# A change to a kernel

A Trainium2 kernel in raw Bass. Each change is traced through the code before it is run; then its result is given, and at the end why.

## The inputs

The reference program's inputs, by name, type and shape:

~~~text
L0_attn_x: float32 [2, 1024, 128]
L0_attn_miu_x: float32 [1, 1, 128]
L0_attn_lambda_: float32 [5, 1, 1, 128]
L0_attn_A_lora: float32 [128, 160]
L0_attn_B_lora: float32 [5, 32, 128]
L0_attn_td_miu: float32 [1, 1, 128]
L0_attn_td_A: float32 [128, 64]
L0_attn_td_B: float32 [64, 128]
L0_attn_u: float32 [2, 64]
L0_attn_Wr: float32 [128, 128]
L0_attn_Wk: float32 [128, 128]
L0_attn_Wv: float32 [128, 128]
L0_attn_Wg: float32 [128, 128]
L0_attn_Wo: float32 [128, 128]
L0_attn_gn_gamma: float32 [128]
L0_attn_gn_beta: float32 [128]
L0_ffn_router_w: float32 [128, 16]
L0_ffn_w1: float32 [16, 128, 256]
L0_ffn_b1: float32 [16, 256]
L0_ffn_w2: float32 [16, 256, 128]
L0_ffn_b2: float32 [16, 128]
L0_c: float32 [2, 128]
L0_wmod: float32 [128, 768]
L1_attn_Wq: float32 [128, 512]
L1_attn_Wk: float32 [128, 512]
L1_attn_Wv: float32 [128, 512]
L1_attn_Wo: float32 [512, 128]
L1_ffn_gate_w: float32 [8, 128]
L1_ffn_w1: float32 [8, 128, 704]
L1_ffn_w2: float32 [8, 704, 128]
L1_ffn_w3: float32 [8, 128, 704]
L1_c: float32 [2, 128]
L1_wmod: float32 [128, 768]
~~~

## The kernel

This version passes the check below. Parts that the changes do not touch are left out, as marked.

~~~python
from contextlib import ExitStack
import numpy as np
import concourse.bass as bass
from concourse import mybir
F32 = mybir.dt.float32
I32 = mybir.dt.int32
U32 = mybir.dt.uint32
ALU = mybir.AluOpType
ACT = mybir.ActivationFunctionType
AX = mybir.AxisListType
P = 128
BATCH, SEQ, C = 2, 1024, 128
CHUNKS = SEQ // P
TILES = BATCH * CHUNKS
LN_EPS = 1e-5
RW_HEADS, RW_DIM = 2, 64
LORA = 32
MIXES = 5
TD_RANK = 64
LEAF = 32
GN_EPS = 1e-5 * RW_HEADS
LEVELS = 7
E0, F0 = 16, 256
EXTRA0 = (BATCH * SEQ - 1) // P
OVER0 = E0 * P
# ... lines 26 to 31 stand in the diff
GROUPS = HL_HEADS * HL_DIM // P
HPG = P // HL_DIM
GAMMA = 0.99
E1, E1_LIVE, F1 = 8, 4, 704
FULL1 = F1 // P
# ... lines 37 to 42 left out
WIDE1 = (UNITS1 - E1_LIVE) // 2 - EARLY1
NARROW1 = UNITS1 + E1_LIVE - 1 - 2 * (WIDE1 + EARLY1)
TABLE1 = WIDE1 + NARROW1
TILES1 = EARLY1 + TABLE1
ALL1 = TILES1 + E1_LIVE
SLOTS1 = E1_LIVE * CAP1 + -(-NARROW1 // 2) * T1
PAY = C + 4
MAIN1 = FULL1 * P
EXPERT1 = 2 * F1 + (FULL1 + 1) * C
def shape_constants():
# ... lines 53 to 55 left out
    parts["ident"] = (row == col)
# ... lines 57 to 74 left out
    parts["pair"] = 2 * (row + SEQ * np.repeat(np.arange(BATCH), 2) - P) + np.tile(np.arange(2), BATCH)
# ... lines 76 to 82 left out
CONST_AT, _ = shape_constants()
CONST_COLS = max(b for _, b in CONST_AT.values())
def bass_adaln_stack(nc, t, out):
    ctx = ExitStack()
    with ctx:
        def sb(name, shape, dt=F32):
            return ctx.enter_context(nc.sbuf_tensor(name, shape, dt))
        def sem(name):
            return ctx.enter_context(nc.semaphore(name))
        const = sb("const", [P, CONST_COLS])
        def cst(name):
            a, b = CONST_AT[name]
            return const[:, a:b]
# ... lines 96 to 102 left out
        bank = [quad[:, i, :] for i in range(4)]
        bank.append(None)
        pair = ctx.enter_context(nc.psum_tensor("pair", [P, 1024], F32))
        bank[4] = ctx.enter_context(nc.psum_tensor("bank6", [P, 512], F32))
# ... lines 107 to 109 left out
        s_w1 = sem("s_w1")
# ... lines 111 to 114 left out
        t["moe1_w"] = nc.dram_tensor("moe1_w", (E1_LIVE, P, EXPERT1), F32, kind="Internal").ap()
        t["moe0_slots"] = nc.dram_tensor("moe0_slots", (SLOTS, PAY0), F32, kind="Internal").ap()
        s_w2 = sem("s_w2")
        mv0 = sb("mv0", [P, TILES, 2])
        rstd0 = sb("rstd0", [P, TILES])
        h_pay = sb("h_pay", [P, TILES, PAY0])
        h_all = h_pay[:, :, 0:C]
        router = sb("router", [P, E0])
        s_router = sem("s_router")
        gate = sb("g_gate", [P, E1_LIVE])
        gate_rows = sb("g_gate_rows", [P, E1_LIVE, C])
        s_gate = sem("s_gate1")
        yt = sb("e_yt", [P, TILES, C])
        weight = sb("router_weight", [P, TILES])
        slot0 = sb("slot_of_token", [P, TILES], U32)
        s_back = [sem(f"s_back{c}") for c in range(CHUNKS)]
        mx0 = sb("r_mx", [P, TILES, 8])
        oh0 = sb("r_oh", [P, TILES, E0])
# ... lines 133 to 149 stand in the diff
def rwkv_parameters(t):
    return {
        "lamb": ([P, MIXES], t["lambda_cols"]),
        "miu": ([P, 1], t["miu_col"]),
# ... lines 154 to 161 left out
        "td_b": ([TD_RANK, C], t["L0_attn_td_B"]),
        "wT": ([P, 5, C], t["rwkv_wT"].rearrange("w k n -> k w n")),
    }
USED0 = {"lora": ("miu", "a_lora"), "mix": ("lamb", "b_pad", "b_last"), "project": ("td_a", "wT", "td_b", "td_miu"),
# ... lines 166 to 172 stand in the diff
        def sem(name):
            return nc.alloc_semaphore(name)
        cT = sb("cT", [P, 2, BATCH])
        eT = sb("eT", [P, 2, BATCH])
# ... lines 177 to 180 left out
        stats = sb("stats", [P, TILES, 6])
        shift0 = sb("minus_mean_rstd", [P, TILES])
        s_c, s_ident, s_const = sem("s_c"), sem("s_ident"), sem("s_const")
        s_wmod = [sem("s_wmod0"), sem("s_wmod1")]
        s_x0, s_x, s_w0 = sem("s_x0"), sem("s_x"), {n: sem("s_w0_" + n) for n in USED0}
        s_exp, s_silu, s_cols, s_colv = sem("s_exp"), sem("s_silu"), sem("s_cols"), sem("s_colv")
# ... lines 187 to 266 left out
        s_gate = sem("s_gate")
# ... lines 268 to 270 left out
        h_bc = h_all.rearrange("p (b c) n -> p b c n", b=BATCH)
# ... lines 272 to 275 left out
        idx = sb("r_idx", [P, TILES, 8], U32)
        lg = sb("r_lg", [P, TILES, E0])
        WIDEST = (BATCHES[0][1] - BATCHES[0][0]) * BATCH + 1
# ... lines 279 to 281 left out
        places = sb("r_places", [P, TILES, E0])
        slotf = sb("r_slotf", [P, TILES])
        new_i = sb("r_new_i", [P, E0], I32)
        new = sb("r_new", [P, len(BATCHES), E0 + 1])
# ... lines 286 to 288 left out
        to_over = sb("r_to_over", [P, E0])
        mx_bc = mx[:, :, :].rearrange("p (b c) n -> p b c n", b=BATCH)
        slot_bc = slot[:, :].rearrange("p (b c) -> p b c", b=BATCH)
        s_rxt, s_rht, s_rlog, s_rmx, s_ridx = sem("s_rxt"), sem("s_rht"), sem("s_rlog"), sem("s_rmx"), sem("s_ridx")
# ... lines 293 to 298 stand in the diff
        def halves(a, m):
            return a[:, :].rearrange("p (k h e) -> p k h e", h=2, e=1 << m)
        def per(a, m):
            return a[:, :].rearrange("p (k h) -> p k h", h=2)
# ... lines 303 to 306 left out
        def _(sp):
# ... lines 308 to 310 left out
            sp.dma_start(const[:, 0:2 * P], t["const"][:, 0:2 * P]).then_inc(s_ident, 16)
# ... lines 312 to 314 left out
            for b in range(BATCH):
                sp.dma_start(x_bc[:, b, 1:, :], x_rows[:, b, 1:, :]).then_inc(s_x, 16)
            sp.dma_start(const[:, 2 * P:], t["const"][:, 2 * P:]).then_inc(s_const, 16)
            sp.wait_ge(s_w0["project"], 16 * 4)
            sp.wait_ge(s_x, 16 * BATCH)
            sp.wait_ge(s_const, 16)
            sp.dma_start(router[:, :], t["L0_ffn_router_w"]).then_inc(s_router, 16)
            sp.dma_start(gate[:, :], t["gate_cols"]).then_inc(s_gate1, 16)
            for n in "qkv":
                sp.dma_start(W1[n][:, :], t["L1_attn_W" + n]).then_inc(s_w1, 16)
            turned_wo = t["L1_attn_Wo"].rearrange("(j p) n -> p j n", p=P)
            sp.dma_start(W1["o"][HL_DIM:P, :, :], turned_wo[0:P - HL_DIM]).then_inc(s_w1, 16)
            sp.dma_start(W1["o"][0:HL_DIM, :, :], turned_wo[P - HL_DIM:P]).then_inc(s_w1, 16)
# ... lines 328 to 333 left out
            for e in range(E1_LIVE):
# ... lines 335 to 338 left out
            sp.dma_start(staged[TAIL1:P, :, 2 * F1 + MAIN1:],
                         blank[TAIL1:P, 0:1, 0:C].to_broadcast([P - TAIL1, E1_LIVE, C])).then_inc(s_w2, 16)
            sp.dma_start(t["moe0_slots"][0:USED_ROWS, :].rearrange("(q p) n -> p q n", p=P),
                         blank[:, 0:1, 0:C].to_broadcast([P, USED_ROWS // P, C])).then_inc(s_slab, 16)
            sp.dma_start(wall[:, :, :], t["experts0"].rearrange("e p n -> p e n")).then_inc(s_wall, 16)
# ... lines 344 to 349 stand in the diff
            eng.wait_ge(s_gT, i + 1)
        def steps(eng, front, step, tail):
            front()
            step(0, 0, True, False)
# ... lines 354 to 360 left out
        def _(dve):
# ... lines 362 to 366 left out
            dve.wait_ge(s_exp, 1)
            dve.tensor_scalar(eT[:, :, :], eT[:, :, :], 1.0, None, ALU.add).then_inc(s_silu, 1)
            dve.wait_ge(s_silu, 1)
            dve.reciprocal(eT[:, :, :], eT[:, :, :]).then_inc(s_silu, 1)
# ... lines 371 to 427 left out
            def gate(n):
                dve.scalar_tensor_tensor(out=gT[:, :], in0=eg[:, :], scalar=1.0, in1=bank[0][:, N:2 * N], op0=ALU.add,
                                         op1=ALU.mult).then_inc(s_gate, 1)
            def front():
# ... lines 432 to 437 left out
                dve.wait_ge(s_x, 16 * BATCH)
# ... lines 439 to 496 left out
            def chosen(k, tiles):
                for c in tiles:
# ... lines 499 to 502 left out
                    dve.max(mx_bc[:, c % BATCH, c // BATCH, :], source(k, c)).then_inc(s_rmx, 1)
                for c in tiles:
                    dve.wait_ge(s_rmx, c + 1)
                    dve.max_index(idx[:, c, :], mx_bc[:, c % BATCH, c // BATCH, :], source(k, c)).then_inc(s_ridx, 1)
            def one_hot(k):
# ... lines 508 to 511 left out
                dve.tensor_tensor(oh[:, at, :], cst("iota16")[:, None, :].to_broadcast([P, count, E0]),
                                  idf[:, at, None].to_broadcast([P, count, E0]), ALU.is_equal).then_inc(s_roh, 1)
            def place_of(k):
# ... lines 515 to 520 left out
                dve.scalar_tensor_tensor(out=new_i[:, :], in0=ranked[:, count, :], scalar=float(P), in1=full_k[:, :],
                                         op0=ALU.add, op1=ALU.subtract).then_inc(s_place, 1)
                dve.tensor_tensor(beyond[:, here, :], ranked, full_k[:, None, :].to_broadcast([P, count + 1, E0]),
                                  ALU.is_ge).then_inc(s_place, 1)
                dve.wait_ge(s_place, k * 10 + 1)
                dve.tensor_scalar(new_i[:, :], new_i[:, :], 7, None, ALU.logical_shift_right).then_inc(s_place, 1)
                dve.wait_ge(s_place, k * 10 + 3)
                dve.tensor_copy(new[:, k, 1:], new_i[:, :]).then_inc(s_place, 1)
                dve.wait_ge(s_place, k * 10 + 4)
                dve.tensor_tensor_scan(ends[:, k, :], cst("ones")[:, 0:E0 + 1], new[:, k, :], 0.0, ALU.mult,
                                       ALU.add).then_inc(s_place, 1)
                dve.wait_ge(s_place, k * 10 + 5)
                dve.scalar_tensor_tensor(out=delta[:, :], in0=ends[:, k, 0:E0], scalar=float(P), in1=over_k[:, :],
                                         op0=ALU.mult, op1=ALU.add).then_inc(s_place, 1)
                dve.wait_ge(s_place, k * 10 + 6)
                dve.tensor_tensor(shift[:, here, :], beyond[:, here, :],
                                  delta[:, None, :].to_broadcast([P, count + 1, E0]), ALU.mult).then_inc(s_place, 1)
                dve.wait_ge(s_place, k * 10 + 7)
                dve.tensor_tensor(target[:, here, :], shift[:, here, :], ranked, ALU.add).then_inc(s_place, 1)
                dve.wait_ge(s_place, k * 10 + 8)
                dve.tensor_tensor(places[:, at, :], target[:, 0:count, :], oh[:, at, :], ALU.mult).then_inc(s_place, 1)
                dve.wait_ge(s_place, k * 10 + 9)
                dve.tensor_reduce(slotf[:, at], places[:, at, :], AX.X, ALU.add).then_inc(s_place, 1)
            def next_of(k):
# ... lines 545 to 548 left out
                dve.tensor_copy(new[:, k + 1, 0:1], ends[:, k, E0:]).then_inc(s_next, 1)
# ... lines 550 to 552 left out
                dve.tensor_scalar(to_over[:, :], full_at[:, :], -1.0, float(OVER0), ALU.mult, ALU.add).then_inc(s_next, 1)
# ... lines 554 to 556 left out
            def step(i, q, prepare, tail):
# ... lines 558 to 563 left out
                for m in lv:
# ... lines 565 to 570 left out
                    dve.tensor_tensor(halves(rl[m + 1], m)[:, :, 1], halves(rl[m], m)[:, :, 1],
                                      tp[:, :, 0:1].to_broadcast([P, N >> (m + 1), 1 << m]), ALU.mult).then_inc(s_r, 1)
# ... lines 573 to 604 left out
                for k in range(4):
                    rows = slice(k * LEAF, (k + 1) * LEAF)
                    dve.tensor_copy(att[rows, :, rows], leafs[rows, :, :]).then_inc(s_att, 1)
# ... lines 608 to 626 left out
                place_of(2)
                next_of(2)
            def route_last(n, q):
                chosen(3, range(14, 16))
                one_hot(3)
# ... lines 632 to 637 stand in the diff
            def difference(n):
                pool.wait_ge(s_ht, n * 2 + 2)
                pool.wait_ge(s_carry, n + 1)
                pool.tensor_tensor(dxa[:, :, :], hT[:, :, 0:P], hT[:, :, 1:], ALU.subtract).then_inc(s_dxa, 1)
# ... lines 642 to 645 left out
            def deviations(c0, c1):
                pool.wait_ge(s_var, BATCH * c1)
                count = 2 * ((FIRST, NEXT, REST).index((c0, c1)))
# ... lines 649 to 652 left out
            def shifts(c0, c1):
                done = 2 * ((FIRST, NEXT, REST).index((c0, c1)) - 1)
# ... lines 655 to 676 left out
            def gated_heads(n, q):
                pool.wait_ge(s_z, n + 1)
                pool.wait_ge(s_gate, n + 1)
# ... lines 680 to 692 left out
            def slots_of(k):
                a, b = BATCHES[k]
                pool.wait_ge(s_place, k * 10 + 10)
                pool.tensor_copy(slot_bc[:, :, a:b].rearrange("p b c -> p c b"), place_cb[:, a:b, :]).then_inc(s_slot, 1)
                if k == 0:
                    pool.wait_ge(s_slab, 16)
                pool.wait_ge(s_slot, k + 1)
            def send(tiles):
                for n in tiles:
                    c = n % BATCH * CHUNKS + n // BATCH
                    pool.indirect_dma_start(out=t["moe0_slots"], out_offset=bass.IndirectOffsetOnAxis(
                        ap=slot[:, c:c + 1], axis=0), in_=h_all[:, c, :], in_offset=None).then_inc(s_sent, 16)
            def step(i, q, prepare, tail):
# ... lines 706 to 728 left out
                if i == CHUNKS - 2:
                    slots_of(0)
                    send(range(0, 2))
                if i == CHUNKS - 1:
                    send(range(2, 6))
                if tail:
                    moe_deviation(i - 1, 1 - q)
            def send_first(n, q):
                send(range(6, 8))
            def send_second(n, q):
                slots_of(1)
                send(range(8, 9))
            def send_third(n, q):
                send(range(9, 10))
            def send_last(n, q):
                send(range(10, 12))
# ... lines 745 to 751 stand in the diff
        @block.scalar
        def _(act):
            sources = rwkv_parameters(t)
            def load(group):
# ... lines 756 to 760 left out
            act.activation(eT[:, :, :], cT[:, :, :], ACT.Exp, scale=-1.0).then_inc(s_exp, 1)
# ... lines 762 to 765 left out
            def modulate(n):
                act.wait_ge(s_xt, n + 1)
                act.wait_ge(s_carry, n + 1)
                for b in range(BATCH):
                    act.activation(hT[:, b, 1:], bank[1][:, b * P:(b + 1) * P], ACT.Identity,
                                   bias=mod_col[:, 0, 0, b:b + 1], scale=mod_col[:, 0, 1, b:b + 1]).then_inc(s_ht, 1)
            def norm(n):
                act.wait_ge(s_shift, 2 if n < NEXT[1] else 4)
                for b in range(BATCH):
                    c = n + b * CHUNKS
                    act.activation(xn[:, b, :], x_bc[:, b, n, :], ACT.Identity, bias=shift0[:, c:c + 1],
                                   scale=rstd[:, c:c + 1]).then_inc(s_xn, 1)
            def doubled(n, q, src, dst, plain):
                a, d = halves(src[q][0], 0), halves(dst, 0)
                act.activation(d[:, :, plain], a[:, :, plain], ACT.Copy).then_inc(s_diag, 1)
                act.activation(d[:, :, 1 - plain], a[:, :, 1 - plain], ACT.Copy, scale=bonus[:, 0:1]).then_inc(s_diag, 1)
            def lora_tanh(n):
                act.wait_ge(s_lora, n + 1)
                act.activation(lh[:, :], bank[1][:, 0:N], ACT.Tanh).then_inc(s_lh, 1)
                rows = slice(3 * LORA, 4 * LORA)
                act.activation(lh4[rows, :], bank[1][rows, N:2 * N], ACT.Tanh).then_inc(s_lh, 1)
# ... lines 787 to 789 left out
            def take_k_v(n, q):
                act.wait_ge(s_proj, n * 3 + 1)
                act.activation(kls[q][0][:, :], bank[2][:, 0:N], ACT.Copy).then_inc(s_evac, 1)
                act.activation(vs[q][:, :, :], bank[2][:, N:2 * N].rearrange("p (b n) -> p b n", b=BATCH),
                               ACT.Copy).then_inc(s_evac, 1)
            def take_decay_r_g(n, q):
# ... lines 796 to 798 left out
                act.activation(ew[:, :], bank[1][:, N:2 * N], ACT.Exp, bias=td_miu[:, 0:1]).then_inc(s_ew, 1)
                act.wait_ge(s_ew, n * 2 + 1)
                act.activation(tots[q][0][:, :], ew[:, :], ACT.Exp, scale=-1.0).then_inc(s_ew, 1)
                act.wait_ge(s_proj, n * 3 + 2)
                act.activation(rls[q][0][:, :], bank[3][:, 0:N], ACT.Copy).then_inc(s_evac, 1)
                act.wait_ge(s_proj, n * 3 + 3)
                act.activation(eg[:, :], bank[0][:, N:2 * N], ACT.Tanh, scale=0.5).then_inc(s_gT, 1)
# ... lines 806 to 813 left out
            def scale_heads(n, q):
                act.wait_ge(s_zt, n + 1)
                act.activation(zT[:, :, :], bank[4][:, N:2 * N].rearrange("p (b n) -> p b n", b=BATCH), ACT.Identity,
                               bias=beta[:, 0:1], scale=gamma[:, 0:1]).then_inc(s_z, 1)
            def take_logits(n):
                act.wait_ge(s_rlog, n + 1)
                act.activation(lg[:, n * BATCH:(n + 1) * BATCH, :],
                               bank[2][:, 256:256 + BATCH * E0].rearrange("p (b e) -> p b e", b=BATCH),
                               ACT.Copy).then_inc(s_rlg, 1)
            def take_h(n):
                act.wait_ge(s_rxt, n + 1)
                act.activation(hTr[:, :, :], bank[2][:, 0:N].rearrange("p (b n) -> p b n", b=BATCH),
                               ACT.Copy).then_inc(s_rht, 1)
            def step(i, q, prepare, tail):
                rl, kl = rls[q], kls[q]
                start(act, i)
                for m in lv:
# ... lines 831 to 834 left out
                    act.activation(halves(rl[m + 1], m)[:, :, 0], halves(rl[m], m)[:, :, 0],
                                   ACT.Copy).then_inc(s_rc, 1)
                    act.activation(halves(kl[m + 1], m)[:, :, 1], halves(kl[m], m)[:, :, 1],
                                   ACT.Copy).then_inc(s_rc, 1)
# ... lines 839 to 852 left out
                if prepare:
                    act.wait_ge(s_ktT, i + 1)
                    act.activation(ktm[:, :, :], bank[4][:, 0:N].rearrange("p (b n) -> p b n", b=BATCH),
                                   ACT.Copy).then_inc(s_ktm, 1)
                    decay_tanh(i + 1)
                    take_k_v(i + 1, 1 - q)
                scores = pair[:, :].rearrange("p (u n) -> p u n", u=4)
                act.wait_ge(s_leaf, i * 5 + 5)
                act.activation(att[0:64, :, 64:128], scores[0:64, :, 160:224], ACT.Copy).then_inc(s_off, 1)
                act.activation(att[0:32, :, 32:64], scores[0:32, :, 224:256], ACT.Copy).then_inc(s_off, 1)
                act.activation(att[64:96, :, 96:128], scores[64:96, :, 224:256], ACT.Copy).then_inc(s_off, 1)
                if prepare:
                    take_decay_r_g(i + 1, 1 - q)
                if i + 2 < CHUNKS:
                    norm(i + 2)
            def take_last_but_one(n, q):
                take_h(n - 1)
# ... lines 870 to 875 stand in the diff
                pe.wait_ge(s_wmod[layer], 16)
                for n in range(2):
                    at = layer * 4 + n * 2
                    last = pe.matmul(bank[3][:, at:at + 2], wmod[:, layer, n * C:(n + 1) * C], silu_c[:, layer, :],
                                     start=True, stop=True)
                last.then_inc(s_cols, 1)
            def rows(layer, parts, out):
                for k, part in enumerate(parts):
                    for b in range(BATCH):
                        at = (k * 2 + b) * C
                        last = pe.matmul(out[:, at:at + C], silu_c[:, layer, b:b + 1].to_broadcast([P, P]),
                                         wmod[:, layer, part * C:(part + 1) * C], start=True, stop=True)
                last.then_inc(s_rows, 1)
            def transpose_x(n):
                pe.wait_ge(s_xn, n * BATCH + BATCH)
                for b in range(BATCH):
                    last = pe.transpose(bank[1][:, b * P:(b + 1) * P], xn[:, b, :], cst("ident"))
# ... lines 893 to 898 left out
            def mix(n):
                pe.wait_ge(s_lh, n * 2 + 2)
                if not isinstance(n, int) or n:
                    pe.wait_ge(s_gate, n)
                for f in range(4):
                    rows = slice(f * LORA, (f + 1) * LORA)
                    pe.matmul(mixed(f), b_pad[rows, f, :], lh[rows, :], start=True, stop=True,
                              tile_position=(f * LORA, 0))
                rows = slice(3 * LORA, 4 * LORA)
# ... lines 908 to 947 left out
            def leaf_scores(slot, k_op, r_op):
                for u in range(4):
                    h, b = u // 2, u % 2
                    rows = slice(h * RW_DIM, (h + 1) * RW_DIM)
# ... lines 952 to 961 left out
            def keep_busy(count, of=4):
                for _ in range(count):
                    pe.matmul(bank[of][:, 0:N], cst("ident"), const[:, 0:N], start=True, stop=True)
# ... lines 965 to 984 left out
            def first_rows(k):
                out, first, count, wide = blocks(k)
                if k == 0:
                    pe.wait_ge(s_const, 16)
                    rows = cst("first16")
                else:
                    pe.wait_ge(s_place, k * 10 - 2)
                    rows = target[:, blocks(k - 1)[2], :]
# ... lines 993 to 1004 left out
            def step(i, q, prepare, tail):
# ... lines 1006 to 1036 left out
                if i == CHUNKS - 2:
                    pe.wait_ge(s_place, 8)
# ... lines 1039 to 1047 left out
                for b in range(BATCH):
                    for k in (0, 2):
                        s0 = b * P + k * LEAF
                        for h in range(RW_HEADS):
                            rows, at = slice(h * RW_DIM, (h + 1) * RW_DIM), (h * BATCH + b) * 256
# ... lines 1053 to 1055 left out
                for b in range(BATCH):
                    for h in range(RW_HEADS):
                        rows, at = slice(h * RW_DIM, (h + 1) * RW_DIM), (h * BATCH + b) * 256
# ... lines 1059 to 1098 left out
            def drain(n, q):
                transpose_h(n - 1)
                keep_busy(3, 3)
                first_rows(2)
                logits(n - 1)
                keep_busy(2, 3)
                ranks(2)
                transpose_heads(n, q)
                keep_busy(4, 3)
                output(n, q)
                keep_busy(3, 3)
                first_rows(3)
                keep_busy(5, 3)
                transpose_h(n)
# ... lines 1113 to 1125 stand in the diff
        def sem(name):
# ... lines 1127 to 1150 stand in the diff
        def down(k):
            return bank[k][:, 3 * P:4 * P]
        def weights(n):
            return wall[:, n, :] if n < E0 else wdyn[:, n - E0, :]
        @block.sync
        def _(sp):
            rows = t["moe0_slots"][0:USED_ROWS, :].rearrange("(e p) n -> p e n", p=P)
            def load_weights(d):
                e = sp.value_load(expert[0:1, d:d + 1], min_val=0, max_val=E0 - 1)
                sp.dma_start(wdyn[:, d, :], t["experts0"][bass.ds(e, 1), :, :].rearrange("e p n -> p (e n)"))\
                    .then_inc(s_wt[d], 16)
# ... lines 1162 to 1173 stand in the diff
                store(a, b)
        @block.gpsimd
        def _(pool):
            pool.wait_ge(s_out, 16 * len(STORES))
# ... lines 1178 to 1187 stand in the diff
                    act.activation(hid[n % DEPTH][:, f, :], bank[n % DEPTH][:, f * P:(f + 1) * P], ACT.Gelu,
# ... lines 1189 to 1208 stand in the diff
            def results(n):
                dve.wait_ge(e_down, n + 1)
                dve.tensor_copy(yg[:, n, :], down(n % DEPTH)).then_inc(e_y, 1)
            for n in range(-2, ALL + 3):
                if n + 2 < ALL:
                    inputs(n + 2)
                if n >= 3:
# ... lines 1216 to 1238 stand in the diff
                    pe.wait_ge(s_wall, 16)
                if n >= E0:
                    pe.wait_ge(s_wt[n - E0], 16)
                for f in range(2):
                    last = pe.matmul(bank[n % DEPTH][:, f * P:(f + 1) * P], weights(n)[:, f * P:(f + 1) * P],
                                     xgT[n % DEPTH][:, :], start=True, stop=True)
                last.then_inc(e_up, 1)
            def down_product(n):
                pe.wait_ge(e_gelu, 2 * n + 2)
                for f in range(2):
                    pe.matmul(down(n % DEPTH), hid[n % DEPTH][:, f, :], weights(n)[:, F0 + f * P:F0 + (f + 1) * P],
                              start=(f == 0), stop=False)
                pe.matmul(down(n % DEPTH), weights(n)[:, W0 - 1:W0].to_broadcast([P, P]), cst("ident"), start=False,
                          stop=True).then_inc(e_down, 1)
            for n in range(-2, ALL + 3):
                if n + 2 < ALL:
                    transpose(n + 2)
                if 0 <= n < ALL:
# ... lines 1257 to 1259 left out
            pe.wait_ge(e_y, ALL - 1)
            for _ in range(14):
                pe.matmul(bank[0][:, 0:2 * P], cst("ident"), const[:, 0:2 * P], start=True, stop=True)
def layer1_phase(nc, t, const, x_sb, x_bc, eps_pow, sbw, mod_col, mod_row, quad, bank, pair, cst, hT_all, W, s_w1, s_w2,
                 s_fill, gate_rows, yt, weight, slot0, s_back, wall, h_all, out):
    with ExitStack() as ctx:
        def sb(name, shape, dt=F32):
            return ctx.enter_context(nc.sbuf_tensor(name, shape, dt))
        def sem(name):
            return nc.alloc_semaphore(name)
# ... lines 1270 to 1292 left out
        s_gated, s_x = sem("h_s_gated"), sem("h_s_x")
        E = E1_LIVE
# ... lines 1295 to 1301 left out
        mx = sb("g_mx", [P, BATCH, 8])
# ... lines 1303 to 1321 left out
        ends = sb("g_ends", [1, E])
        step_of = sb("g_step_of", [1, E])
        le = sb("g_le", [1, TABLE1, E])
        ln = sb("g_ln", [1, TABLE1, E])
        te = sb("g_te", [1, TABLE1])
# ... lines 1327 to 1347 left out
        p_xn, p_turn, p_hT = sem("p_s_xn"), sem("p_s_turn"), sem("p_s_hT")
# ... lines 1349 to 1357 left out
        NT, NB = ALL1, 3
# ... lines 1359 to 1361 left out
        xg = [sb(f"f_xg{k}", [P, 2, PAY]) for k in range(NB)]
# ... lines 1363 to 1384 left out
        def live(i, k, d, last=UNITS):
# ... lines 1386 to 1413 left out
        def halves(n):
            return 1 if EARLY1 <= n < EARLY1 + 2 * NARROW1 and (n - EARLY1) % 2 else 2
        def before(n):
            return sum(halves(m) for m in range(n))
        def sent(q, n):
            return 16 * sum(halves(m) for m in range(n) if m % 2 == q)
        def entry(n):
            m = n - EARLY1
            return WIDE1 + m // 2 if halves(n) == 1 else m // 2 if m < 2 * NARROW1 else m - NARROW1
# ... lines 1423 to 1430 left out
        COUNT = (CHUNKS - 1, PER + 1)
        LATE = 3
        @block.tensor
        def _(pe):
# ... lines 1435 to 1446 stand in the diff
            pe.sem_inc(s_mask, 1)
# ... lines 1448 to 1453 stand in the diff
                b, j = q // GROUPS, q % GROUPS
                cols = slice(j * P, (j + 1) * P)
                hT = hT_all[:, b * CHUNKS + m, :]
                if j == 0:
                    pe.wait_ge(p_hT, m * BATCH + (b + 1))
                pe.wait_ge(s_qkv, (now + 3) * 2)
                if 0 <= i < CHUNKS - 1 and k in (5, 6):
                    pe.wait_ge(p_hT, (i + 1) * BATCH + k - 4)
                if enters(i, k):
                    enter(*enters(i, k))
# ... lines 1464 to 1467 left out
            def token_major(i, k):
# ... lines 1469 to 1474 left out
                if live(i, k, 1):
                    q = unit(i, k, 1)[1]
                    pe.wait_ge(s_qkv, (now + 3) * 2)
                    pe.transpose(token[:, 0:P], qk[q][:, 1, :], cst("ident"))
# ... lines 1479 to 1599 left out
            def turn(n):
# ... lines 1601 to 1605 left out
                for k in range(halves(n)):
                    rows = xg[n % NB][:, k, 0:C] if n < TILES1 else pays[(CHUNKS - 1) % 2][:, k, 0, 0:C]
# ... lines 1608 to 1655 left out
        def _(act):
            act.sem_inc(s_x, BATCH)
            def enter(c, b):
                act.wait_ge(p_turn, c * BATCH + b + 1)
                act.activation(hT_all[:, b * CHUNKS + c, :], entering(c, b), ACT.Identity, bias=mod_col[:, 1, 0, b:b + 1],
                               scale=mod_col[:, 1, 1, b:b + 1]).then_inc(p_hT, 1)
            for b in range(BATCH):
                enter(0, b)
            def step(i, k):
# ... lines 1665 to 1674 left out
                if live(i, k, 2):
# ... lines 1676 to 1679 left out
                    act.activation(vt[q][:, :], proj[:, 2 * P:3 * P], ACT.Copy,
                                   scale=cst("decay_inv")[:, 0:1]).then_inc(s_qkv, 1)
                    if enters(i, k):
                        enter(*enters(i, k))
                if live(i, k, 1):
                    q = unit(i, k, 1)[1]
                    act.wait_ge(s_tok, filled(i, k))
                    act.activation(kqt[q][:, :, :], token[:, 0:2 * P].rearrange("p (k n) -> p k n", k=2), ACT.Copy,
                                   scale=GAMMA ** P).then_inc(s_kqt, 1)
                    act.activation(kg[q][:, 0, :], token[:, 0:P], ACT.Copy,
                                   scale=cst("decay_inv")[:, 0:1]).then_inc(s_kqt, 1)
# ... lines 1691 to 1694 left out
                if k % GROUPS == 2 and live(i, k, -3):
# ... lines 1696 to 1699 left out
                    act.activation(added[b][:, :], token[:, 3 * P:4 * P], ACT.Copy,
                                   scale=cst("decay_out")[:, 0:1]).then_inc(s_outc, 1)
# ... lines 1702 to 1736 left out
        def _(dve):
# ... lines 1738 to 1935 left out
                dve.tensor_tensor_scan(pair_ends[:, :], cst("ones")[0:1, 0:E], npair[:, :], 0.0, ALU.mult,
                                       ALU.add).then_inc(s_tab, 1)
# ... lines 1938 to 1947 left out
                dve.tensor_tensor_scan(ends[:, :], cst("ones")[0:1, 0:E], rest[:, :], 0.0, ALU.mult,
                                       ALU.add).then_inc(s_tab, 1)
# ... lines 1950 to 2040 left out
        def _(pool):
# ... lines 2042 to 2076 left out
            def send(m, b, k):
                pay, slot = pays[m % 2], slots_of[m % 2]
                pool.indirect_dma_start(out=t["moe1_slots"], out_offset=bass.IndirectOffsetOnAxis(
                    ap=slot[:, b * 2 + k:b * 2 + k + 1], axis=0), in_=pay[:, b, k, :], in_offset=None)\
                    .then_inc(r_sent[m % 2], 16)
# ... lines 2082 to 2085 left out
                pool.tensor_scalar(pays[q][:, :, :, C], cst("pair").rearrange("p (b k) -> p b k", b=BATCH),
                                   float(2 * P * (q - 1)), None, ALU.add).then_inc(s_gset, 1)
# ... lines 2088 to 2171 left out
        def _(sp):
# ... lines 2173 to 2185 left out
            def load(n):
                s = halves(n)
                rows, at = (full_row, n) if n < EARLY1 else (row_of, entry(n))
# ... lines 2189 to 2213 left out
            rows = out.rearrange("b (c p) n -> b p c n", p=P)
# ... lines 2215 to 2269 left out
~~~

## The check

Each version is built for the chip and then run in the instruction-level simulator with its race detector on. The run must end, and the outputs must be finite and agree with the reference within bounds. A version can fail by a data race, a semaphore race, a deadlock, NaN or inf, wrong values, a read of memory that it has not written, or a refusal by the build. The simulator fills memory that was never written with NaN and refuses most reads of bytes that still belong to an earlier tile.

## Change 1, to the kernel above

~~~diff
--- before.py
+++ after.py
@@ -26,6 +26,7 @@
 USED_ROWS = OVER0 + EXTRA0 * P
 SLOTS = USED_ROWS
 BATCHES = ((0, 4), (4, 6), (6, 7), (7, 8))
+STATIC0 = ((0, 2), (2, 4), (4, 8), (8, 12), (12, 16))
 W0 = 2 * F0 + 3
 PAY0 = C
 HL_HEADS, HL_DIM = 16, 32
@@ -133,17 +134,18 @@
         idf0 = sb("r_idf", [P, TILES])
         ends0 = sb("r_ends", [P, len(BATCHES), E0 + 1])
         s_sent0, s_wall = sem("r_s_sent"), sem("s_wall")
+        expert0 = sb("expert_of_tile", [1, EXTRA0], I32)
+        s_static = [sem(f"e_s_static{g}") for g in range(len(STATIC0))]
         W0T = {n: sb(n, shape) for n, (shape, _) in rwkv_parameters(t).items()}
         halves = [pair[:, 0:512], pair[:, 512:1024]]
         wall = sb("wall", [P, E0, W0])
         with nc.cleanup_on_exit():
             rwkv_phase(nc, t, const, x_sb, x_bc, eps_pow, mod_col, mod_row, bank, pair, cst, W0T, mv0, rstd0, W1, s_w1,
                        s_w2, sbw, h_all, blank, s_fill, router, s_router, gate, s_gate,
-                       wall, s_wall, mx0, oh0, idf0, ends0, slot0, s_sent0)
+                       wall, s_wall, mx0, oh0, idf0, ends0, slot0, s_sent0, gate_rows, yt, weight, expert0, s_static)
         with nc.sbuf_tensor("hT_all", [P, TILES, P], F32) as hT_all:
             with nc.cleanup_on_exit():
-                expert_phase(nc, t, const, bank + halves, cst, wall, s_wall, h_all, ends0, s_sent0, mx0,
-                             gate, gate_rows, s_gate, yt, weight, slot0, s_back)
+                expert_phase(nc, t, const, bank + halves, cst, wall, s_wall, yt, slot0, s_back, expert0, s_static)
                 layer1_phase(nc, t, const, x_sb, x_bc, eps_pow, sbw[:, 1], mod_col, mod_row, quad, bank, pair, cst,
                              hT_all, W1, s_w1, s_w2, s_fill, gate_rows, yt, weight, slot0, s_back, wall, h_all,
                              out)
@@ -166,7 +168,7 @@
          "heads": ("bonus", "gamma", "beta")}
 def rwkv_phase(nc, t, const, x_sb, x_bc, eps_pow, mod_col, mod_row, bank, pair, cst, W0T, mv, rstd, W1, s_w1, s_w2,
                sbw_all, h_all, blank, s_fill, router, s_router, gate, s_gate1, wall, s_wall, mx, oh, idf, ends,
-               slot, s_sent):
+               slot, s_sent, gate_rows, yt, weight, expert, s_static):
     with ExitStack() as ctx:
         def sb(name, shape, dt=F32):
             return ctx.enter_context(nc.sbuf_tensor(name, shape, dt))
@@ -293,6 +295,10 @@
         s_roh, s_rank, s_place, s_rlg, s_slot = sem("s_roh"), sem("s_rank"), sem("s_place"), sem("s_rlg"), sem("s_slot")
         s_slab, s_next = sem("s_slab"), sem("s_next")
         s_nst, s_nrstd, s_nmod = sem("s_nst"), sem("s_nrstd"), sem("s_nmod")
+        le = sb("r_le", [1, EXTRA0, len(BATCHES), E0])
+        te = sb("r_te", [1, EXTRA0])
+        gelu_in = sb("r_gelu", [P, 1])
+        s_step, s_exps, s_grow, s_pace = sem("r_s_step"), sem("r_s_exps"), sem("r_s_grow"), sem("r_s_pace")
         block = ctx.enter_context(nc.Block())
         flat = "p b n -> p (b n)"
         lv = [mm for mm in range(LEVELS)]
@@ -344,6 +350,10 @@
             slots = t["moe1_slots"].rearrange("(q k p) n -> k p q n", k=2, p=P)
             for k in range(2):
                 sp.dma_start(slots[k], blank[:, k:k + 1, :].to_broadcast([P, SLOTS1 // T1, PAY])).then_inc(s_fill, 16)
+            sp.wait_ge(s_sent, 16 * TILES)
+            static = t["moe0_slots"][0:OVER0, :].rearrange("(e p) n -> p e n", p=P)
+            for g, (a, b) in enumerate(STATIC0):
+                sp.dma_start(yt[:, a:b, :], static[:, a:b, :]).then_inc(s_static[g], 16)
         def start(eng, i):
             if not isinstance(i, int) or i:
                 eng.wait_ge(s_state, i * 2)
@@ -632,6 +642,21 @@
                 place_of(3)
             steps(dve, front, step, (statistics, last_but_one, normalise, place_last_but_one, output, moe_input,
                                      route_last))
+            dve.wait_ge(s_place, len(BATCHES) * 10)
+            for k in range(len(BATCHES)):
+                dve.tensor_tensor(le[:, :, k, :], ends[0:1, k, None, 1:].to_broadcast([1, EXTRA0, E0]),
+                                  cst("iota15")[0:1, :, None].to_broadcast([1, EXTRA0, E0]), ALU.is_le).then_inc(s_step, 1)
+            dve.wait_ge(s_step, len(BATCHES))
+            dve.tensor_reduce(te[:, :], le[:, :, :, :].rearrange("p d k e -> p d (k e)"), AX.X, ALU.add)\
+                .then_inc(s_step, 1)
+            dve.wait_ge(s_step, len(BATCHES) + 1)
+            dve.tensor_copy(expert[:, :], te[:, :]).then_inc(s_step, 1)
+            dve.wait_ge(s_step, len(BATCHES) + 2)
+            dve.tensor_scalar(expert[:, :], expert[:, :], E0 - 1, None, ALU.bitwise_and).then_inc(s_step, 1)
+            dve.wait_ge(s_exps, 1)
+            dve.tensor_scalar(weight[:, :], weight[:, :], 1.0, None, ALU.add).then_inc(s_exps, 1)
+            dve.wait_ge(s_exps, 2)
+            dve.reciprocal(weight[:, :], weight[:, :]).then_inc(s_exps, 1)
         @block.gpsimd
         def _(pool):
             pool.sem_inc(s_iter, 1)
@@ -745,7 +770,9 @@
                 slots_of(2)
                 send(range(12, 14))
                 slots_of(3)
-                send(range(14, 16))
+                for n in range(14, 16):
+                    send(range(n, n + 1))
+                    pool.sem_inc(s_pace, 1)
             steps(pool, front, step, (send_first, deviation, send_second, gated_heads, send_third, add, moe_deviation,
                                       send_last))
             pool.wait_ge(s_iter, CHUNKS + 1)
@@ -870,6 +897,11 @@
             def take_last(n, q):
                 take_h(n)
             steps(act, front, step, (take_last_but_one, scale_heads, take_last))
+            act.wait_ge(s_rmx, TILES)
+            act.activation(weight[:, :], mx[:, :, 0], ACT.Exp, scale=-1.0).then_inc(s_exps, 1)
+            act.wait_ge(s_grow, 1)
+            act.activation(gate_rows[:, :, :], pair[:, 0:E1_LIVE * C].rearrange("p (e n) -> p e n", e=E1_LIVE), ACT.Copy)
+            act.activation(gelu_in[:, :], cst("ones")[:, 0:1], ACT.Gelu)
         @block.tensor
         def _(pe):
             def columns(layer):
@@ -1113,13 +1145,23 @@
                 logits(n)
                 ranks(3)
             steps(pe, front, step, (drain,))
+            keep_busy(2, 3)
+            pe.wait_ge(s_gate1, 16)
+            for e in range(E1_LIVE):
+                last = pe.matmul(pair[:, e * C:(e + 1) * C], gate[:, e:e + 1].to_broadcast([P, P]), cst("ident"),
+                                 start=True, stop=True)
+            last.then_inc(s_grow, 1)
+            pe.wait_ge(s_slot, len(BATCHES))
+            keep_busy(4, 3)
+            for n in range(2):
+                pe.wait_ge(s_pace, n + 1)
+                keep_busy(3 - n, 3)
 def gather_results(pool, t, yt, slot, c, s_back):
     for b in range(BATCH):
         n = b * CHUNKS + c
         pool.indirect_dma_start(out=yt[:, n, :], out_offset=None, in_=t["moe0_slots"],
                                 in_offset=bass.IndirectOffsetOnAxis(ap=slot[:, n:n + 1], axis=0)).then_inc(s_back[c], 16)
-def expert_phase(nc, t, const, bank, cst, wall, s_wall, h_all, ends, s_sent, mx, gate,
-                 gate_rows, s_gate, yt, weight, slot, s_back):
+def expert_phase(nc, t, const, bank, cst, wall, s_wall, yt, slot, s_back, expert, s_static):
     with ExitStack() as ctx:
         def sb(name, shape, dt=F32):
             return ctx.enter_context(nc.sbuf_tensor(name, shape, dt))
@@ -1127,24 +1169,18 @@
             return nc.alloc_semaphore(name)
         ALL = E0 + EXTRA0
         DEPTH = len(bank)
-        LOADS = ((0, 2), (2, 4), (4, 8), (8, 12), (12, 16))
         OVER = ((0, 2), (2, 6), (6, 11), (11, EXTRA0))
         STORES = ((0, 4), (4, 8), (8, 12), (12, 16), (16, 20), (20, 24), (24, 28), (28, ALL))
-        le = sb("r_le", [1, EXTRA0, len(BATCHES), E0])
-        te = sb("r_te", [1, EXTRA0])
-        expert = sb("expert_of_tile", [1, EXTRA0], I32)
         wdyn = sb("e_w", [P, EXTRA0, W0])
-        xg = sb("e_xg", [P, ALL, C])
+        xg = sb("e_xg", [P, EXTRA0, C])
         xgT = [sb(f"e_xgT{k}", [P, P]) for k in range(DEPTH)]
         hid = [sb(f"e_hid{k}", [P, 2, P]) for k in range(DEPTH)]
         yg = sb("e_yg", [P, ALL, C])
-        s_step, s_tile, s_exp = sem("r_s_step"), sem("r_s_tile"), sem("r_s_exp")
-        s_x = [sem(f"e_s_x{g}") for g in range(len(LOADS) + len(OVER))]
+        s_x = [sem(f"e_s_x{g}") for g in range(len(OVER))]
         s_wt = [sem(f"e_s_wt{d}") for d in range(EXTRA0)]
         s_out = sem("e_s_out")
         e_xt, e_xc, e_up, e_gelu, e_down, e_y = (sem("e_s_xt"), sem("e_s_xc"), sem("e_s_up"), sem("e_s_gelu"),
                                                  sem("e_s_down"), sem("e_s_y"))
-        s_grow, s_growc = sem("e_s_grow"), sem("e_s_growc")
         block = ctx.enter_context(nc.Block())
         def tr(k):
             return bank[k][:, 2 * P:3 * P]
@@ -1162,12 +1198,8 @@
             def store(a, b):
                 sp.wait_ge(e_y, b)
                 sp.dma_start(rows[:, a:b, :], yg[:, a:b, :]).then_inc(s_out, 16)
-            sp.wait_ge(s_sent, 16 * TILES)
-            for g, (a, b) in enumerate(LOADS):
-                sp.dma_start(xg[:, a:b, :], rows[:, a:b, :]).then_inc(s_x[g], 16)
             for g, (a, b) in enumerate(OVER):
-                sp.dma_start(xg[:, E0 + a:E0 + b, :], rows[:, E0 + a:E0 + b, :]).then_inc(s_x[len(LOADS) + g], 16)
-            sp.wait_ge(s_tile, 1)
+                sp.dma_start(xg[:, a:b, :], rows[:, E0 + a:E0 + b, :]).then_inc(s_x[g], 16)
             for d in range(EXTRA0):
                 load_weights(d)
             for a, b in STORES:
@@ -1178,10 +1210,6 @@
             gather_results(pool, t, yt, slot, 0, s_back)
         @block.scalar
         def _(act):
-            act.wait_ge(s_grow, 1)
-            act.activation(gate_rows[:, :, :], bank[6][:, 0:E1_LIVE * C].rearrange("p (e n) -> p e n", e=E1_LIVE),
-                           ACT.Copy).then_inc(s_growc, 1)
-            act.activation(weight[:, :], mx[:, :, 0], ACT.Exp, scale=-1.0).then_inc(s_exp, 1)
             for n in range(ALL):
                 act.wait_ge(e_up, n + 1)
                 for f in range(2):
@@ -1189,20 +1217,6 @@
                                    bias=weights(n)[:, 2 * F0 + f:2 * F0 + f + 1]).then_inc(e_gelu, 1)
         @block.vector
         def _(dve):
-            for k in range(len(BATCHES)):
-                dve.tensor_tensor(le[:, :, k, :], ends[0:1, k, None, 1:].to_broadcast([1, EXTRA0, E0]),
-                                  cst("iota15")[0:1, :, None].to_broadcast([1, EXTRA0, E0]), ALU.is_le).then_inc(s_step, 1)
-            dve.wait_ge(s_step, len(BATCHES))
-            dve.tensor_reduce(te[:, :], le[:, :, :, :].rearrange("p d k e -> p d (k e)"), AX.X, ALU.add)\
-                .then_inc(s_step, 1)
-            dve.wait_ge(s_step, len(BATCHES) + 1)
-            dve.tensor_copy(expert[:, :], te[:, :]).then_inc(s_step, 1)
-            dve.wait_ge(s_step, len(BATCHES) + 2)
-            dve.tensor_scalar(expert[:, :], expert[:, :], E0 - 1, None, ALU.bitwise_and).then_inc(s_tile, 1)
-            dve.wait_ge(s_exp, 1)
-            dve.tensor_scalar(weight[:, :], weight[:, :], 1.0, None, ALU.add).then_inc(s_exp, 1)
-            dve.wait_ge(s_exp, 2)
-            dve.reciprocal(weight[:, :], weight[:, :]).then_inc(s_exp, 1)
             def inputs(n):
                 dve.wait_ge(e_xt, n + 1)
                 dve.tensor_copy(xgT[n % DEPTH][:, :], tr(n % DEPTH)).then_inc(e_xc, 1)
@@ -1216,23 +1230,15 @@
                     results(n - 3)
         @block.tensor
         def _(pe):
-            pe.wait_ge(s_gate, 16)
-            for e in range(E1_LIVE):
-                last = pe.matmul(bank[6][:, e * C:(e + 1) * C], gate[:, e:e + 1].to_broadcast([P, P]), cst("ident"),
-                                 start=True, stop=True)
-            last.then_inc(s_grow, 1)
-            for _ in range(3):
-                pe.matmul(bank[5][:, 0:2 * P], cst("ident"), const[:, 0:2 * P], start=True, stop=True)
             def transpose(n):
                 if n < E0:
-                    pe.wait_ge(s_x[[b > n for _, b in LOADS].index(True)], 16)
+                    pe.wait_ge(s_static[[b > n for _, b in STATIC0].index(True)], 16)
                 else:
-                    pe.wait_ge(s_x[len(LOADS) + [b > n - E0 for _, b in OVER].index(True)], 16)
+                    pe.wait_ge(s_x[[b > n - E0 for _, b in OVER].index(True)], 16)
                 if n >= DEPTH:
                     pe.wait_ge(e_y, n - DEPTH + 1)
-                if n == 6:
-                    pe.wait_ge(s_growc, 1)
-                pe.transpose(tr(n % DEPTH), xg[:, n, :], cst("ident")).then_inc(e_xt, 1)
+                rows = yt[:, n, :] if n < E0 else xg[:, n - E0, :]
+                pe.transpose(tr(n % DEPTH), rows, cst("ident")).then_inc(e_xt, 1)
             def up(n):
                 pe.wait_ge(e_xc, n + 1)
                 if n == 0:
@@ -1435,12 +1441,9 @@
             def enter(c, b):
                 pe.wait_ge(p_xn, c * BATCH + b + 1)
                 pe.transpose(entering(c, b), pxn[:, b, :], cst("ident")).then_inc(p_turn, 1)
-            for _ in range(5):
-                pe.matmul(bank[2][:, 0:2 * P], cst("ident"), const[:, 0:2 * P], start=True, stop=True)
-            for b in range(BATCH):
-                enter(0, b)
-            pe.wait_ge(p_hT, BATCH)
-            pe.wait_ge(s_w1, 16 * 5)
+            def keep_on(n):
+                for _ in range(n):
+                    pe.matmul(bank[2][:, 0:2 * P], cst("ident"), const[:, 0:2 * P], start=True, stop=True)
             pe.sem_inc(s_qkv, 2)
             pe.sem_inc(s_kqt, 2)
             pe.sem_inc(s_ng, 3)
@@ -1448,6 +1451,12 @@
             pe.sem_inc(s_gc, 1)
             pe.sem_inc(s_oc, 3)
             pe.sem_inc(s_ac, 1)
+            pe.wait_ge(s_w1, 16 * 5)
+            keep_on(8)
+            for b in range(BATCH):
+                enter(0, b)
+            keep_on(2)
+            pe.wait_ge(p_hT, BATCH)
             def project(i, k):
                 now = i * PER + k
                 m, q = unit(i, k, 2)
~~~

### Trace

1. Hunks in diff order.
 - `STATIC0`: five tile ranges covering 0..16.
 - Outer buffers: `expert0` [1,15] I32 and `s_static` x5. The call arguments change in both phases.
 - `rwkv_phase` signature and locals: `le` [1,15,4,16], `te`, `gelu_in`, `s_step`, `s_exps`, `s_grow`, `s_pace`.
 - SP in the rwkv block: waits `s_sent`, then loads static slot rows into `yt`.
 - DVE in the rwkv block: the expert table and the `weight` add/reciprocal move here.
 - Pool: the last two sends are split, each followed by `s_pace`.
 - ACT: `weight` Exp, `gate_rows` copy from `pair[:, 0:512]`, a Gelu on a ones column.
 - PE: gate matmuls into `pair[:, 0:512]`, with `keep_busy` on bank 3.
 - `expert_phase`: `xg` shrinks to 15 tiles, the static loads are gone, transposes read `yt`, and the `s_growc`, `s_tile` and `s_exp` waits are gone.
 - Layer 1 PE: warm-up matmuls on bank 2 and the `s_w1` wait are reordered around `enter`.

2. Static loads. Does `yt` hold sent rows before it is read? SP runs `sp.wait_ge(s_sent, 16 * TILES)` = 256, the full total of 16 indirect DMAs, so no partial count can pass it. Pool waited `s_slab` 16 before its first send, so the zero fill precedes the sends. `static[:, a:b, :]` covers 16 slots of 128 rows; `yt` is [P,16,128], and `PAY0 = C`, so shapes agree. Each group has its own semaphore: 16 reached means landed.

3. Who reads `yt`? `transpose(0)` selects the first `b > 0`, group 0; `transpose(5)` selects group 2 (4..8); `transpose(15)` selects group 4. For n = 16, `s_x[0]` and `xg[:, 0, :]`; for n = 30, n-E0 = 14, the last group (11..15). Indices match.

4. Can a result store overwrite DRAM rows still being loaded? `store(0,4)` waits `e_y` 4, which follows transposes 0..3 and so `s_static[0]` and `[1]`. `store(4,8)` waits `e_y` 8, after group 2. The rest follow alike. Gathering chunk 0 writes `yt[:, 0]` and `yt[:, 8]` after `s_out` reaches its total; all stores follow all `e_y` increments, hence the transposes reading `yt`. Ordered.

5. OVER loads in the expert phase no longer have a wait printed beside them. SP itself passed `s_sent` 256 before issuing the static loads, in its own earlier stream. `s_sent0` and `s_static` are created outside `nc.cleanup_on_exit()`, just as `s_wall` is, which also crosses that boundary. This closes by program order of the issuer.

6. Expert table. `dve.wait_ge(s_place, len(BATCHES) * 10)` needs 40. `place_of` makes ten increments: new_i, beyond, shift right, copy, scan, delta, shift, target, places, reduce. Four calls make 40. `ends[0:1, k, None, 1:]` gives 16 columns broadcast to [1,15,16]. `s_step` goes 4, 5, 6 before the bitwise op, each read preceded by its wait. SP's `value_load` of `expert` has lost `s_tile`; it now lies in a later block after a cleaned-up one. That requires the boundary to order engines; its implementation is not printed.

7. Weight. ACT waits `s_rmx` 16; `chosen` increments once per tile for 16 tiles. Exp increments `s_exps` to 1, DVE add to 2, DVE reciprocal to 3; the waits 1 and 2 each have one possible predecessor. No new cycle appears: ACT's final wait is for `s_grow` from PE, which needs only `s_gate1` before its matmuls.

8. Pace. PE waits `s_slot` 4 (one increment per `slots_of`, four calls) and `s_pace` 1 then 2. Pool increments after issuing sends 14 and 15 and does not wait for PE at that point. `pool.sem_inc` is already used on that engine. No deadlock.

9. Does the gate matmul overwrite live `pair` data? `pair[:, 0:512]` is one bank. The scores of the last step are read by the ACT and DVE attention copies, whose consumers precede the output products that `drain` uses. The remaining question is `ranked`, read by DVE until increment 38 of `s_place`. PE goes from `ranks(3)` through `keep_busy(2, 3)` and `s_gate1`, with no `s_place` wait.

10. Where is `ranked`? `blocks(k)` is left out. In `drain`, `first_rows(3)` is followed by `keep_busy(5, 3)` and `transpose_h(n)` before `ranks(3)`. The Trainium skill, on PSUM, states that a `first_mm` clears the bits of the whole bank in the written quadrants, so a sum left open across these calls cannot sit in bank 3, where `keep_busy` uses `start=True`, nor comfortably in bank 2. Banks 0, 1, 4, 5 or either half of `pair` remain. If it were `pair[:, 0:512]`, the gate matmul would collide with DVE; if the upper half, banks differ. The old code used the lower half for gate rows too, which fits either reading. No printed line settles it.

11. Keep-busy matmuls: bank 3, columns 0:256, the same target `drain` already writes after the last readers of that bank have been awaited earlier. The ACT copy of `gate_rows` waits `s_grow`, attached to the last gate matmul. The Trainium skill, on TensorE, states matmuls complete in program order, so one increment covers all four. In the expert phase ACT no longer copies gate rows from bank 6, so the removed `n == 6` wait has nothing left to guard.

12. Operands: the Gelu input is an SBUF constant, loaded before PE's `s_const` wait, which ACT follows through `s_grow`. `gelu_in` is only written. Space: `le` needs 15·4·16·4 = 3840 bytes per partition in the rwkv phase, `te` 60; the phase total cannot be formed. The expert phase loses 8192 bytes of `xg`.

13. Layer 1. Early `sem_inc` calls only credit initial slots sooner; later increments still depend on PE projections. `s_w1` comes from DMAs issued in the rwkv phase, so no cycle. `keep_on(2)` now follows `enter(0, b)`, while ACT may read `entering(0, b)`. If that target lay in bank 2, this would collide; the definition of `entering` is left out. The old order had the bank 2 warm-up before `enter` and proves nothing about this.

14. Weighing. Every printed handoff closes: loads, stores, table, weight, pace. The riskiest new access is PE writing `pair[:, 0:512]` while DVE may still read `ranked`, with the bank 2 warm-up second; both depend on unseen placements. No printed line shows either overlap. For the moved data, the closing line is `sp.wait_ge(s_sent, 16 * TILES)`. The forecast is a pass, with a PSUM race the likeliest failure.

Verdict before the run: it passes the check (chance of passing: 66 in 100).

### Result

The version passed the check. It also gave the right result on a Trainium2 chip.

## Why change 1 passed

A near version failed with a semaphore race:

~~~text
SemaphoreRace: PE (I-3801) waits for semaphore $113 r_s_sent >= 240, which can be met by Pool (I-1537) (incremented it to 16), Pool (I-1540) (incremented it to 32), Pool (I-1585) (incremented it to 48), Pool (I-1588) (incremented it to 64), Pool (I-1591) (incremented it to 80), Pool (I-1594) (incremented it to 96), Pool (I-1602) (incremented it to 112), Pool (I-1605) (incremented it to 128), Pool (I-1616) (incremented it to 144), Pool (I-1622) (incremented it to 160), Pool (I-1632) (incremented it to 176), Pool (I-1635) (incremented it to 192), Pool (I-1641) (incremented it to 208), Pool (I-1644) (incremented it to 224), Pool (I-1650) (incremented it to 240) and also by Pool (I-1540) (increm [cut]
~~~

From that version to this one:

~~~diff
--- before.py
+++ after.py
@@ -299,5 +299,5 @@
         te = sb("r_te", [1, EXTRA0])
         gelu_in = sb("r_gelu", [P, 1])
-        s_step, s_exps, s_grow = sem("r_s_step"), sem("r_s_exps"), sem("r_s_grow")
+        s_step, s_exps, s_grow, s_pace = sem("r_s_step"), sem("r_s_exps"), sem("r_s_grow"), sem("r_s_pace")
         block = ctx.enter_context(nc.Block())
         flat = "p b n -> p (b n)"
@@ -771,5 +771,7 @@
                 send(range(12, 14))
                 slots_of(3)
-                send(range(14, 16))
+                for n in range(14, 16):
+                    send(range(n, n + 1))
+                    pool.sem_inc(s_pace, 1)
             steps(pool, front, step, (send_first, deviation, send_second, gated_heads, send_third, add, moe_deviation,
                                       send_last))
@@ -1152,6 +1154,7 @@
             pe.wait_ge(s_slot, len(BATCHES))
             keep_busy(4, 3)
-            pe.wait_ge(s_sent, 16 * (TILES - 1))
-            keep_busy(2, 3)
+            for n in range(2):
+                pe.wait_ge(s_pace, n + 1)
+                keep_busy(3 - n, 3)
 def gather_results(pool, t, yt, slot, c, s_back):
     for b in range(BATCH):
~~~

The easiest place to break was the pacing of the last `keep_busy` matmuls while Pool's final sends run. All 16 indirect DMAs use `.then_inc(s_sent, 16)`, 256 in total. The near version had PE execute `pe.wait_ge(s_sent, 16 * (TILES - 1))`, a wait for 240 of 256. Any 15 of the 16 DMAs can bring the semaphore to 240, so different sets of increments meet it. The message says this: `r_s_sent >= 240` can be met by one list from Pool (I-1537) to Pool (I-1650) "and also by" another, where its text is cut.

This version paces PE with `pool.sem_inc(s_pace, 1)` after each of sends 14 and 15, and `pe.wait_ge(s_pace, n + 1)`. Only Pool raises `s_pace`, by 1, twice, in its instruction order, so values 1 and 2 each have one origin. They mean that the send was issued, not that it landed; that suffices, since the `keep_busy` operands are constants. The real handoff remains SP's `sp.wait_ge(s_sent, 16 * TILES)`, which needs all 16 increments.

The rule against a wait that different increments can meet comes from the check and the message. The Trainium skill's page on DMA supports it: DMA engines finish independently, and an intermediate count does not tell which bytes have landed.

The trace in hindsight. The forecast was right. Step 2 decided it for the data: 256 is the full total of `s_sent`, so no partial count passes. Step 8 read the `s_pace` counts correctly, but tested them only for deadlock; it did not ask whether different increments could meet the waits, the fault of the near version. In step 4 the clause that all stores follow all `e_y` increments is too wide: `store(a, b)` waits `e_y` at `b`, so only the last store waits for `ALL`; the conclusion stands, since the total of `s_out` includes that store. Steps 9, 10, 11 and 13 rested partly on left-out lines. The simulator pass shows no race reported on `pair` or bank 2 in this build; the placement of `ranked` and `entering` stays unprinted. The correct chip result is a separate run, and does not prove each of those orderings.

To carry over. When a wait is added on a semaphore that several DMAs in flight raise, check that each increment it does not count is ordered after the wait or after the increments it counts. To pace an engine on issue alone, check that a separate semaphore is raised by the issuing engine in its own order.
